# A change to a kernel

A Trainium2 kernel in Tile. Each change is traced through the code before it is run; then its result is given, and at the end why.

## The inputs

From the reference program:

~~~python
kernel_name = 'mk_gnn_ffn_d2_gnn_r16_b8f389'
~~~

The reference program's inputs, by name, type and shape:

~~~text
x: float32 [3125, 256]
src: int32 [100000]
dst: int32 [100000]
edge_weight: float32 [100000]
L0_gnn_weight: float32 [5, 256, 256]
L0_gnn_w_ih: float32 [768, 256]
L0_gnn_w_hh: float32 [768, 256]
L0_gnn_b_ih: float32 [768]
L0_gnn_b_hh: float32 [768]
L0_ffn_W1: float32 [256, 1024]
L0_ffn_b1: float32 [1024]
L0_ffn_Wg: float32 [1024, 8]
L0_ffn_bg: float32 [8]
L0_ffn_Wd: float32 [8, 1024, 256]
L0_ffn_bd: float32 [8, 256]
L1_gnn_W: float32 [8, 256, 32]
L1_gnn_a: float32 [8, 160]
L1_ffn_gate_w: float32 [256, 16]
L1_ffn_gate_b: float32 [16]
L1_ffn_w1: float32 [16, 256, 512]
L1_ffn_b1: float32 [16, 512]
L1_ffn_w2: float32 [16, 512, 256]
L1_ffn_b2: float32 [16, 256]
L1_ffn_gamma: float32 [256]
L1_ffn_beta: float32 [256]
~~~

## The kernel

This version passes the check below. Parts that the changes do not touch are left out, as marked.

~~~python
from contextlib import ExitStack
import concourse.bass as bass
import concourse.tile as tile
from concourse import mybir
from concourse._compat import with_exitstack
F32 = mybir.dt.float32
F32R = mybir.dt.float32r
BF = mybir.dt.bfloat16
I32 = mybir.dt.int32
AF = mybir.ActivationFunctionType
ALU = mybir.AluOpType
AX = mybir.AxisListType
PSUM = bass.MemoryType.PSUM
DRAM = bass.MemoryType.DRAM
SYNC = lambda: mybir.DependencyInfo(mybir.DependencyClass.Sync, mybir.DependencyReason.DATA)
P = 128
# ... lines 17 to 19 left out
NT = 25
NP = NT * P
# ... lines 22 to 24 left out
NCS = 832
NSL = NCS * P
# ... lines 27 to 33 left out
HEADS = 8
HD = D // HEADS
R = D + HEADS
BIG = 1.0e30
GEXP = 8
HID = 1024
KH = HID // P
MT0 = 32
MEXP = 16
# ... lines 43 to 46 left out
NI = 2 * NT
# ... lines 48 to 64 left out
def ln_stats(nc, pool, xt, n):
    st = pool.tile([P, n, 6], F32, name=f"ln_st{n}")
    mv = pool.tile([P, n, 2], F32, name=f"ln_mv{n}")
    rs = pool.tile([P, n], F32, name=f"ln_rs{n}")
# ... lines 69 to 75 left out
def ln_rows(nc, pool, xt, out, n):
    mv, rs = ln_stats(nc, pool, xt, n)
    for t in range(n):
        nc.vector.tensor_scalar(out[:, t], xt[:, t], mv[:, t, 0:1], rs[:, t:t + 1], op0=ALU.subtract, op1=ALU.mult)
def tables(keep,tc,dram,src_c,dst_c,w_c,src_r,tab,rec,ident,loads,first,also):
    nc=tc.nc
    st=ExitStack()
    cp=st.enter_context(tc.tile_pool(name="tc_",bufs=1))
# ... lines 84 to 92 left out
    before=cp.tile([P,P],F32,name="before")
    nc.vector.tensor_scalar(before,ti,0.0,None,op0=ALU.is_gt)
# ... lines 95 to 111 left out
    with tc.tile_pool(name="tp0",bufs=1) as tp:
# ... lines 113 to 147 left out
    wk=st.enter_context(tc.tile_pool(name="twk",bufs=2))
    pa=st.enter_context(tc.tile_pool(name="tpa",bufs=2,space=PSUM))
    ended=[]
    def adjacency():
# ... lines 152 to 158 left out
        def sums(k,same,nxt):
            b=k//8
            if k%8==0: B[b,"s"]=pa.tile([P,16,3],F32,name="sums")
            for i in range(2):
                ops=[(same[j][:,(2+i)*P:(3+i)*P],2*k+j) for j in range(i,2)]
# ... lines 164 to 215 left out
    def onehots(pool,c0,n,na,hi):
        lo=pool.tile([P,n,P],BF,name="lo")
# ... lines 218 to 229 left out
    def counts(first):
        with tc.tile_pool(name="tcn",bufs=3) as cn:
            ops=[]
            for c0 in range(0,NC,8):
                yield
                if c0%16==0: hi=cn.tile([P,16,NT],BF,name="hi")
                lo=onehots(cn,c0,8,5,None if c0%16 else hi)
                yield
                for a in ops: nc.tensor.matmul(*a[:3],start=(a[3]==0),stop=(a[3]==NC-1))
                ops=[(tot,lo[:,i],hi[:,c0%16+i],c0+i) for i in range(8)]
# ... lines 240 to 243 left out
    def bases():
        with tc.tile_pool(name="tb",bufs=1) as tb:
# ... lines 246 to 261 left out
    slot=cp.tile([P,NC],F32,name="slot")
    cnt2=cp.tile([P,NC],F32,name="cnt2")
    f=lambda t: t.rearrange("p n c -> p (n c)")
    def ranks(rk,p1,also):
        def lows(lo,c0,a,b):
            nc.vector.tensor_tensor(lo[:,a:b],niob[:,None,:].to_broadcast([P,b-a,P]),nlo[:,c0+a:c0+b,None].to_broadcast([P,b-a,P]),ALU.is_equal)
        def begin(b):
            c0=b*16
            lo=rk.tile([P,16,P],BF,name="lo"); hi=rk.tile([P,16,NT],BF,name="hi",bufs=3)
# ... lines 271 to 301 left out
        def finish(b,g,ct,hi):
            c0=b*16
# ... lines 304 to 316 left out
        for b in range(NBT):
            c0=b*16
            lo,hi=nxt.pop(0)
# ... lines 320 to 377 left out
    with tc.manual_schedule(engines={mybir.EngineType.PE,mybir.EngineType.DVE}):
        next(pairs,None)
        with gpr, tc.tile_pool(name="gprp",bufs=2,space=PSUM) as prp:
# ... lines 381 to 384 left out
        with tc.tile_pool(name="gno",bufs=2) as pre, tc.tile_pool(name="rwk",bufs=2) as rk, tc.tile_pool(name="tps",bufs=1,space=PSUM) as p1:
# ... lines 386 to 405 left out
class Gated:
    def __init__(self,tc,st,dram,x,wT,wihT,whhT,bih,bhh,ident):
        self.tc,self.st,self.ident=tc,st,ident
# ... lines 409 to 434 left out
    def norms(self,pre,psum):
        nc,hT,Hh,Hl=self.tc.nc,self.hT,self.Hh,self.Hl
        G={}
        def apply(t):
            xt,mv,rs=G[t//5]; i=t%5
# ... lines 440 to 462 left out
    def run(self,tab,order,x1,xn1):
        tc,nc,st,hT,Hh,Hl,vd,ident,x3=self.tc,self.tc.nc,self.st,self.hT,self.Hh,self.Hl,self.vd,self.ident,self.x3
# ... lines 465 to 492 left out
        def make_gates(l,c0,wd,pa):
            cs=slice(c0,c0+wd)
            S={}
# ... lines 496 to 504 left out
            def prod(o,ih,hh):
                ps=pp.tile([P,512],F32,name="pg",bufs=3)
                ops=[]
# ... lines 508 to 530 left out
            def last():
                t0=c0//P; n=(NT if c0+wd>=N else (c0+wd)//P)-t0
                sv=gx.tile([P,4,6],F32,name="sv",bufs=1); mv=gx.tile([P,4,2],F32,name="mv",bufs=1); rs=gx.tile([P,4],F32,name="rs",bufs=1)
# ... lines 534 to 547 left out
                nc.vector.tensor_scalar_add(rs[:,0:n],mv[:,0:n,1],1e-5)
                nc.scalar.activation(rs[:,0:n],rs[:,0:n],AF.Sqrt)
                nc.vector.reciprocal(rs[:,0:n],rs[:,0:n])
                for i in range(0,n,2):
                    m=min(2,n-i)
                    o=gx.tile([P,512],F32,name="d")[:,0:m*D].rearrange("p (m d) -> p m d",m=m)
                    for j in range(m):
                        nc.vector.tensor_scalar(o[:,j],xr[i//2][:,j],mv[:,i+j,0:1],rs[:,i+j:i+j+1],op0=ALU.subtract,op1=ALU.mult)
                    nc.gpsimd.dma_start(xn13[:,t0+i:t0+i+m],o)
                    yield
            def gen():
# ... lines 559 to 562 left out
                for j in range(KF):
                    r,d=S["new",j]
# ... lines 565 to 569 left out
        def advance(n=1):
            for _ in range(n):
                while live:
                    try: next(live[0]); break
                    except StopIteration: live.pop(0)
        for l in range(LAYERS):
            wv=weights(vd[l])
            for ci,(c0,wd) in enumerate(CH):
                cs=slice(c0,c0+wd)
                pa=[pp.tile([P,512],F32,name=f"pa{j}") for j in range(KF)]
                for t0,nb in BL:
# ... lines 581 to 586 left out
                    nc.scalar.copy(ah,af)
                    nc.vector.tensor_tensor(at,af,ah.bitcast(F32),ALU.subtract)
                    for i in range(nb):
                        s=t0+i
                        if l and ci==0 and s%2==0:
# ... lines 592 to 598 left out
                if ci==0:
                    while live: advance()
                    split(nc,*V,wv)
                live.append(make_gates(l,c0,wd,pa))
        while live: advance()
class Dispatch:
    def __init__(self,tc,name,pool,dram,E,SC,TC,MT,spare):
# ... lines 606 to 608 left out
        self.xid=dram.tile([NK*P*P,1],I32,name=f"xid{name}")
# ... lines 610 to 614 left out
        self.before=pool.tile([P,P],BF,name=f"be{name}")
        nc.vector.tensor_scalar(self.before,ti,0.0,None,op0=ALU.is_gt)
        self.ones=pool.tile([P,P],BF,name=f"on{name}"); nc.vector.memset(self.ones,1.0)
# ... lines 618 to 622 left out
    def add(self,fw,pp,oh,ids):
        nc,tc,E=self.tc.nc,self.tc,self.E
        n=oh.shape[1]; bc=[P,n,E]
        ob=fw.tile([P,8,E],BF,name="ob")[:,0:n]; nc.vector.tensor_copy(ob,oh)
# ... lines 627 to 629 left out
        nc.tensor.matmul(f(pr[:,1]),self.ones,f(ob),start=True,stop=True)
        at=fw.tile([P,8,E],F32,name="at")[:,0:n]
        nc.vector.tensor_tensor(at,pr[:,0],self.off[:,None,:].to_broadcast(bc),ALU.add)
# ... lines 633 to 646 left out
    def finish(self,fa,pp,pool):
# ... lines 648 to 667 left out
        nc.vector.tensor_tensor(ge,mf[:,:,None].to_broadcast(bm),inc[:,None,0:E-1].to_broadcast(bm),ALU.is_ge)
        ef=fa.tile([P,MT],F32,name="ef"); nc.vector.tensor_reduce(ef,ge,AX.X,ALU.add)
        eid=pool.tile([P,MT],I32,name=f"eid{self.name}"); nc.vector.tensor_copy(eid,ef)
        nc.vector.tensor_mul(ge,ge,nf[:,None,0:E-1].to_broadcast(bm))
        jf=fa.tile([P,MT],F32,name="jf"); nc.vector.tensor_reduce(jf,ge,AX.X,ALU.add)
        nc.vector.tensor_sub(jf,mf,jf)
        col=fa.tile([P,MT],F32,name="col")
        nc.vector.tensor_scalar(jf,jf,float(TC),None,op0=ALU.mult)
        nc.vector.scalar_tensor_tensor(col,ef,float(SC),jf,op0=ALU.mult,op1=ALU.add)
# ... lines 677 to 680 left out
        nc.vector.tensor_sub(own,own,col)
        nc.vector.tensor_mul(own,own,far)
        nc.vector.tensor_add(col,col,own)
        cc=fa.tile([P,MT,TC],F32,name="cc")
        for c in range(TC): nc.vector.tensor_scalar(cc[:,:,c],col,float(c),None,op0=ALU.add)
        ps=pp.tile([P,MT*TC],F32,name="pi_",bufs=1)
        for k in range(NK):
            o=fa.tile([P,MT*TC],F32,name="oc",bufs=2)
            nc.vector.tensor_scalar(o,cc.rearrange("p m c -> p (m c)"),pf[:,k:k+1],None,op0=ALU.is_equal)
# ... lines 690 to 693 left out
def ffn0(tc,xn,W1,b1,Wg,bg,Wd,bd,yt,pall,ident,down,dram,beside):
# ... lines 695 to 697 left out
    hd=dram.tile([NP,HID],F32,name="hd")
    xn3=xn.rearrange("(t p) d -> p t d",p=P)
    hd3=hd.rearrange("(t p) d -> p t d",p=P)
    Wdh=fp.tile([P,GEXP,KH,D],F32R,name="Wdh"); Wdl=fp.tile([P,GEXP,KH,D],F32R,name="Wdl")
    with tc.tile_pool(name="f1c",bufs=1,reuse_waits="tile") as fc:
# ... lines 703 to 705 left out
      nc.gpsimd.dma_start(bgb,bg[None,:].to_broadcast([P,GEXP]))
      nc.vector.memset(wg,0.0)
      nc.gpsimd.dma_start(wg[:,:,0:GEXP],Wg.rearrange("(k p) f -> p k f",p=P))
      with tc.tile_pool(name="f1",bufs=2,reuse_waits="tile") as fw, tc.tile_pool(name="f1p",bufs=2,space=PSUM,reuse_waits="tile") as pp:
# ... lines 710 to 713 left out
        dp=Dispatch(tc,"f0",fp,dram,GEXP,25,1,MT0,NP)
# ... lines 715 to 720 left out
        def experts():
# ... lines 722 to 727 left out
            nc.scalar.copy(bh,bt); nc.vector.tensor_copy(bdr[0:32],bh[0:32])
# ... lines 729 to 740 left out
        def rest(t0,nt,wd,HT,lg,g0):
# ... lines 742 to 745 left out
            ls=fw.tile([P,256],F32,name="ls"); nc.scalar.copy(ls[:,0:wd],pl[:,0:wd])
            yield
            for i in range(nt):
                hr=fw.tile([P,HID],F32,name="hr")
                for h in range(2):
                    ps=pp.tile([P,512],F32,name="th",bufs=2)
                    for o in range(4): nc.tensor.transpose(ps[:,o*P:(o+1)*P],HT[:,h*4+o,i*P:(i+1)*P],ident)
# ... lines 753 to 755 left out
                if i==0:
                    for q in range(nt): nc.tensor.transpose(pl[:,256+q*P:256+(q+1)*P],ls[:,q*P:(q+1)*P],ident)
                    nc.vector.tensor_reduce(lg[:,t0-g0:t0-g0+nt],pl[:,256:256+wd].rearrange("p (t j e) -> p t e j",j=4,e=32)[:,:,0:GEXP],AX.X,ALU.add)
        def picks(g0,gn,lg):
            bc=[P,gn,GEXP]
            nc.vector.tensor_add(lg,lg,bgb[:,None,:].to_broadcast(bc))
            tp=fw.tile([P,8],F32,name="top")[:,0:gn]
            nc.vector.tensor_reduce(tp,lg,AX.X,ALU.max)
            nc.vector.tensor_sub(lg,lg,tp[:,:,None].to_broadcast(bc))
            nc.scalar.activation(lg,lg,AF.Exp)
            nc.vector.tensor_reduce(tp,lg,AX.X,ALU.add)
            nc.vector.reciprocal(tp,tp)
            nc.vector.tensor_mul(lg,lg,tp[:,:,None].to_broadcast(bc))
# ... lines 769 to 774 left out
        def columns(c):
# ... lines 776 to 780 left out
            for k in range(KF):
                for i in range(nt): nc.tensor.transpose(ps[:,k,i*P:(i+1)*P],xr[:,i,k*P:(k+1)*P],ident)
# ... lines 783 to 786 left out
        for c,(t0,nt,g0,gn) in enumerate(chunks):
# ... lines 788 to 791 left out
            for o in range(KH):
# ... lines 793 to 797 left out
                nc.scalar.activation(HT[:,o,0:wd],ps,AF.Gelu,bias=b1c[:,o:o+1])
                if o: next(tail,None)
                if o in (0,3,6): next(more,None)
# ... lines 801 to 808 left out
    with tc.tile_pool(name="f2a",bufs=1,reuse_waits="tile") as fa, tc.tile_pool(name="f2ap",bufs=1,space=PSUM,reuse_waits="tile") as pp:
# ... lines 810 to 812 left out
        nc.vector.tensor_scalar(oh40,eid[0:BR],rowe,None,op0=ALU.is_equal)
        nc.vector.tensor_scalar_min(idg,ids,float(NP-1))
    ysc=[]
    with tc.tile_pool(name="f2",bufs=2,reuse_waits="tile") as fw, tc.tile_pool(name="f2p",bufs=2,space=PSUM,reuse_waits="tile") as pp:
        aside=beside()
        def rows(m):
            hr=fw.tile([P,HID],F32,name="hr",bufs=4)
            nc.gpsimd.indirect_dma_start(out=hr,out_offset=None,in_=hd[:,:],in_offset=bass.IndirectOffsetOnAxis(ap=idg[:,m:m+1],axis=0))
            Hh=fw.tile([P,KH,P],F32R,name="Hh",bufs=3); Hl=fw.tile([P,KH,P],F32R,name="Hl",bufs=3)
            ps=pp.tile([P,KH,P],F32,name="tp")
            for o in range(KH): nc.tensor.transpose(ps[:,o],hr[:,o*P:(o+1)*P],ident)
# ... lines 824 to 827 left out
        for m in range(MT0):
            Hh,Hl,v=nxt.pop(0)
            if m+1<MT0: nxt.append(rows(m+1))
            next(aside,None); next(aside,None)
            py=pp.tile([P,D],F32,name="py")
            dy=lambda t,k: t[:,bass.ds(v,1),k].rearrange("p a d -> p (a d)")
            nc.tensor.matmul(py,oh40[:,m:m+1].to_broadcast([BR,P]),bdr,start=True,stop=False)
# ... lines 835 to 841 left out
            if ysc: tc.declare_no_dep(q.ins,group="f0y",reason="each place has its own row")
# ... lines 843 to 847 left out
class Nodes:
# ... lines 849 to 852 left out
    def setup(self):
        tc,nc=self.tc,self.tc.nc
        with tc.tile_pool(name="np0",bufs=1,reuse_waits="tile") as pool:
# ... lines 856 to 859 left out
            for i in range(3):
                nc.scalar.dma_start(coef[:,i],self.a[None,:,i*HD:(i+1)*HD].to_broadcast([P,HEADS,HD]))
            nc.scalar.dma_start(self.a5h.rearrange("p (h o) -> p h o",o=HD),self.a[None,:,4*HD:5*HD].to_broadcast([P,HEADS,HD]))
# ... lines 863 to 875 left out
    def run(self,x1,yt,ysc,pall,x2,tab_d,hs_hi,hs_lo,ident):
# ... lines 877 to 879 left out
        with tc.tile_pool(name="n1",bufs=2,reuse_waits="tile") as fw, tc.tile_pool(name="n1p",bufs=3,space=PSUM,reuse_waits="tile") as pp:
            def rows(t0,n):
# ... lines 882 to 888 left out
                mv,rs=ln_stats(nc,fw,x,n)
                nb=fw.tile([P,5],F32,name="nb")
                nc.vector.scalar_tensor_tensor(nb[:,0:n],mv[:,:,0],-1.0,rs,op0=ALU.mult,op1=ALU.mult)
                xn=fw.tile([P,5,D],F32,name="xn")
                for t in range(n):
                    nc.scalar.activation(xn[:,t],x[:,t],AF.Identity,bias=nb[:,t:t+1],scale=rs[:,t:t+1])
                return xn
            G=[(0,1),(1,2),(3,3)]+[(t0,min(5,NT-t0)) for t0 in range(6,NT,5)]
            tiles=[]; X={}
            for g,(t0,n) in enumerate(G): tiles+=[(g,t0,n,t) for t in range(n)]
            def columns(g,t0,n,t):
                if t==0 and g+1<len(G): X[g+1]=rows(*G[g+1])
                ps=pp.tile([P,KF,P],F32,name="tp")
                for k in range(KF): nc.tensor.transpose(ps[:,k],X[g][:,t,k*P:(k+1)*P],ident)
# ... lines 903 to 907 left out
            for i,(g,t0,n,t) in enumerate(tiles):
                xh,xl=nxt
                if i+1<len(tiles): nxt=columns(*tiles[i+1])
                if t==0: row=fw.tile([P,5,R],F32,name="row")
# ... lines 912 to 916 left out
                h=row[:,t,0:D]; s=t0+t
                nc.scalar.copy(h,ph[:,0:D])
                nc.scalar.copy(hs_hi[:,s,0:D],h)
# ... lines 920 to 923 left out
                q=fw.tile([P,HEADS],F32,name="q")
                nc.vector.tensor_reduce(q,pc.rearrange("p (h o) -> p h o",o=HD),AX.X,ALU.add)
                nc.vector.tensor_add(row[:,t,D:R],ph[:,D:R],q)
                ns=fw.tile([P,HEADS],F32,name="ns")
                nc.vector.scalar_tensor_tensor(ns,ph[:,R:R+HEADS],-1.0,q,op0=ALU.mult,op1=ALU.subtract)
                split(nc,hs_hi[:,s,D:R],hs_lo[:,s,D:R],ns)
                if t==n-1: nc.sync.dma_start(td3[:,t0:t0+n],row[:,0:n])
NG = NCS // 2
# ... lines 932 to 937 stand in the diff
        self.tc,self.dram=tc,dram
        iota_p=cp.tile([P,1],F32,name="iota_p")
        it_i=cp.tile([P,1],I32,name="it_i")
        nc.gpsimd.iota(it_i,pattern=[[0,1]],base=0,channel_multiplier=1)
        nc.vector.tensor_copy(iota_p,it_i)
        self.niota_p=cp.tile([P,1],F32,name="niota_p"); nc.vector.tensor_scalar(self.niota_p,iota_p,-1.0,None,op0=ALU.mult)
        row_i=cp.tile([P,P],I32,name="row_i")
        nc.gpsimd.iota(row_i,pattern=[[1,P]],base=0,channel_multiplier=0)
        iota_r=cp.tile([P,P],F32,name="iota_r")
        nc.vector.tensor_copy(iota_r,row_i)
        ones=cp.tile([1,8],F32,name="ones8"); nc.vector.memset(ones,1.0)
        wa=cp.tile([P,2,2,4,32],F32,name="wa")
        self.acol=cp.tile([P,2,2],F32,name="acol"); self.hsel=cp.tile([P,4],F32,name="hsel"); self.g1_a=g1_a
        self.iota_p,self.iota_r,self.ones,self.wa=iota_p,iota_r,ones,wa
        self.c0r=cp.tile([1,NB],F32,name="c0r")
    def weights(self):
        nc,wa,iota_p,g1_a=self.tc.nc,self.wa,self.iota_p,self.g1_a
# ... lines 955 to 961 left out
        for h in range(4):
            nc.vector.tensor_scalar(hsel[:,h:h+1],iota_p,float(h*HD),None,op0=ALU.is_ge)
        for h in range(3):
            nc.vector.tensor_sub(hsel[:,h:h+1],hsel[:,h:h+1],hsel[:,h+1:h+2])
        for kind in range(2):
            for half in range(2):
                for q in range(4):
                    nc.vector.tensor_scalar(wa[:,kind,half,q,8*q+4*half:8*q+4*half+4],hsel,acol[:,kind,half:half+1],None,op0=ALU.mult)
    def setup(self,keep,rec,recw,ident):
# ... lines 971 to 977 stand in the diff
        cbl=dram.tile([NCS],F32,name="cbl")
        ohl=dram.tile([NB,2,P],F32,name="ohl")
        self.til,self.lol,self.rsl,self.esl,self.cfl,self.cbl,self.ohl=til,lol,rsl,esl,cfl,cbl,ohl
        with tc.tile_pool(name="ep",bufs=1,reuse_waits="tile") as ep, tc.tile_pool(name="epp",bufs=2,space=PSUM,reuse_waits="tile") as epp:
            rc=ep.tile([P,NCS],I32,name="rc")
            q=nc.sync.dma_start(rc,rec.rearrange("(p c) t -> p (c t)",p=P))
            for j in recw: tc.add_manual_dep(q.ins,j.name,SYNC(),reason="the edges by source")
            yield
            srf=ep.tile([P,NCS],F32,name="srf")
            self.dsti=keep.tile([P,NCS],I32,name="dsti"); self.lof=keep.tile([P,NCS],F32,name="lof")
            nc.vector.tensor_single_scalar(self.dsti,rc,(1<<SH)-1,op=ALU.bitwise_and)
            lof=self.lof
            self.sources(rc,srf,lof)
            edge=ep.tile([1,P],F32,name="edge_"); nc.vector.memset(edge,-5.0)
            nc.sync.dma_start(lin[None,0:P],edge)
            nc.sync.dma_start(lin[None,NSL+P:NSL+2*P],edge)
            for dst,srct,off in ((lin,srf,P),(lol,lof,0)):
                for b in range(0,NCS,P):
# ... lines 996 to 1002 stand in the diff
        with tc.tile_pool(name="eq",bufs=1,reuse_waits="tile") as ep:
            Q=104; S8=NCS//Q
            cur=ep.tile([Q,S8,P],F32,name="cur")
            nc.sync.dma_start(cur,lin[P:P+NSL].rearrange("(q s p) -> q s p",s=S8,p=P))
            for shift,lt,ct in ((-1,rsl,cfl),(1,esl,cbl)):
                oth=ep.tile([Q,S8,P],F32,name="oth")
                nc.sync.dma_start(oth,lin[P+shift:P+shift+NSL].rearrange("(q s p) -> q s p",s=S8,p=P))
                f=oth
                nc.vector.tensor_tensor(f,cur,oth,ALU.not_equal)
                nc.vector.tensor_scalar_mul(f,f,-BIG)
                lv=lt.rearrange("b (j q h) p -> j q b h p",j=4,q=4)
                for s8 in range(S8):
                    for hf in range(2):
                        nc.sync.dma_start(lv[s8%4,hf*2+s8//4],f[hf::2,s8,None,:].to_broadcast([NB,HEADS,P]))
                    yield
# ... lines 1018 to 1025 stand in the diff
            nc.sync.dma_start(ohl[:,:,:],oh2)
            nc.sync.dma_start(c0r,rsl[:,0,0:1].rearrange("b s -> s b"))
            nc.vector.tensor_scalar(c0r,c0r,0.0,None,op0=ALU.is_equal)
            tf=ep.tile([1,NG],F32,name="tf")
            nc.sync.dma_start(tf,lin[P:P+NSL].rearrange("(g s) -> g s",s=2*P)[:,0:1].rearrange("g s -> s g"))
            nc.vector.tensor_scalar_min(tf,tf,float(NP-1))
            tid=ep.tile([1,NG],I32,name='tid'); nc.vector.tensor_copy(tid,tf)
            nc.vector.tensor_single_scalar(tid,tid,7,op=ALU.logical_shift_right)
            nc.sync.dma_start(til[:,:],tid)
    def sources(self,rc,srf,lof):
# ... lines 1036 to 1039 left out
        nc.vector.tensor_copy(lof,rc)
        neg=rc.bitcast(F32)
        nc.vector.tensor_scalar(neg,srf,float(NP),-1000.0,op0=ALU.is_ge,op1=ALU.mult)
        nc.vector.tensor_add(lof,lof,neg)
    def run(self,rec,tab_d,hs_hi,hs_lo,acc,ident):
        tc,nc,iota_p,iota_r,ones,wa,c0r=self.tc,self.tc.nc,self.iota_p,self.iota_r,self.ones,self.wa,self.c0r
        til,lol,rsl,esl,cfl,cbl,ohl=self.til,self.lol,self.rsl,self.esl,self.cfl,self.cbl,self.ohl
        st=ExitStack()
        cp=st.enter_context(tc.tile_pool(name="ec",bufs=1,reuse_waits="tile"))
        dsti,lof=self.dsti,self.lof
        hdp=st.enter_context(tc.tile_pool(name="hdp",bufs=11,reuse_waits="tile"))
        wk=st.enter_context(tc.tile_pool(name="wk",bufs=2,reuse_waits="tile"))
# ... lines 1052 to 1056 left out
        QC=4
        nc.gpsimd.memset(acc,0.0)
        carry0=cp.tile([1,HEADS,17],F32,name="carry0"); nc.vector.memset(carry0,-BIG)
        blk={}
        perm=lambda ap: ap.rearrange("o (j q h) -> o h q j",j=4,q=4)
        hqj=lambda ap: ap.rearrange("o h (q j) -> o h q j",q=4)
        def loads(k):
            b=blk[k]={"hd":[],"lt":[],"ohT":[],"oh":[],"ab":{},"df":{},"v":{}}
            for nm,l in (("rs",rsl),("es",esl)):
                t=wk.tile([P,P],F32,name=nm,bufs=3)
                nc.sync.dma_start(t,l[k])
                b[nm]=t
            b["cf"]=wk.tile([1,HEADS,17],F32,name="cf",bufs=3)
            b["cb"]=wk.tile([1,HEADS,17],F32,name="cb",bufs=3)
            nc.vector.memset(b["cf"][:,:,0],-BIG)
            nc.vector.memset(b["cb"][:,:,16],-BIG)
            nc.sync.dma_start(b["cf"][:,:,1:17],cfl[None,None,k*BC:(k+1)*BC].to_broadcast([1,HEADS,BC]))
            nc.sync.dma_start(b["cb"][:,:,0:16],cbl[None,None,k*BC:(k+1)*BC].to_broadcast([1,HEADS,BC]))
            b["tid"]=wk.tile([1,GB],I32,name="tid_",bufs=4)
            nc.sync.dma_start(b["tid"],til[:,k*GB:(k+1)*GB])
            if k:
                b["oh1"]=wk.tile([1,2,P],F32,name="oh1",bufs=3)
                nc.sync.dma_start(b["oh1"],ohl[k-1:k])
            b["l32"]=wk.tile([P,4,4,HEADS],F32,name="l32")
        def gathers(k,s):
            b=blk[k]
            t=hdp.tile([P,QC,R],F32,name="hd")
            for c in range(QC):
# ... lines 1085 to 1099 stand in the diff
        def a_hs(k,g):
            b=blk[k]; s,gl=divmod(g,2)
            v=b["v"].pop(g)
            hp=ps_h.tile([P,2,512],F32,name="hp")
            for c in range(2):
                l=b["ohT"][s][:,(gl*2+c)*P:(gl*2+c+1)*P]
                nc.tensor.matmul(hp[:,c,0:R],l,hs_hi[:,bass.ds(v,1)].rearrange("p a r -> p (a r)"),start=True,stop=False)
                nc.tensor.matmul(hp[:,c,0:R],l,hs_lo[:,bass.ds(v,1)].rearrange("p a r -> p (a r)"),start=False,stop=True)
            df=b["df"][g]=wk.tile([P,2,R],F32,name="df",bufs=3)
            nc.vector.tensor_tensor(df,b["hd"][s][:,gl*2:gl*2+2],hp[:,:,0:R],ALU.subtract)
        def a_t(k,g):
            b=blk[k]; df=b["df"].pop(g); s,gl=divmod(g,2)
            dT=ps_t.tile([P,2,2,P],F32,name="dT")
            for c in range(2):
                for half in range(2):
                    nc.tensor.transpose(dT[:,half,c],df[:,c,half*P:(half+1)*P],ident)
            ab=b["ab"][g]=wk.tile([P,2,2,2,P],F32,name="ab",bufs=3)
            nc.scalar.activation(ab[:,0],dT,AF.Abs)
            nc.scalar.activation(ab[:,1],dT,AF.Square)
            nc.scalar.copy(b["l32"][:,gl*2:gl*2+2,s],df[:,:,D:R])
        def a_red(k,q):
            b=blk[k]
            if q==0: b["al"]=ps_a.tile([P,P],F32,name="al")
            al=b["al"]
            for kind in range(2):
                for half in range(2):
                    for j in range(4):
# ... lines 1127 to 1143 stand in the diff
                nc.tensor.matmul(al[32*j:32*j+32,:],b["l32"][:,j].rearrange("p q h -> p (q h)"),ident,start=False,stop=True,
                    tile_position=(0,32*j),skip_group_check=True)
# ... lines 1146 to 1151 stand in the diff
            nc.vector.tensor_tensor_scan(mf,b["rs"],alpha,-BIG,op0=ALU.add,op1=ALU.max)
            yield
            m=ps_m.tile([P,512],F32,name="pm")
# ... lines 1155 to 1198 stand in the diff
            if k:
                b["sc"]=wk.tile([P,HEADS],F32,name="sc")
                nc.scalar.copy(b["sc"],m[:,136:144])
            yield
        def c_start(k):
            if k:
                u=nc.vector.value_load(blk[k-1]["tid"][0:1,GB-1:GB],min_val=0,max_val=NT-1)
                a=acc[:,bass.ds(u,1),0:D].rearrange("p a (h o) -> p (a h) o",o=HD)
                nc.vector.tensor_tensor(a,a,blk[k]["sc"][:,:,None].to_broadcast([P,HEADS,HD]),ALU.mult)
# ... lines 1208 to 1233 stand in the diff
            b=blk[k]
            u=nc.vector.value_load(b["tid"][0:1,g:g+1],min_val=0,max_val=NT-1)
            a=acc[:,bass.ds(u,1)].rearrange("p a r -> p (a r)")
            nc.vector.tensor_tensor(a,a,b["ag"],ALU.add)
        LAG=2*GB
        def at(f,t,n=GB):
            if 0<=t<NB*n: f(*divmod(t,n))
        with tc.manual_schedule(engines={mybir.EngineType.PE,mybir.EngineType.DVE,mybir.EngineType.Activation}):
            part=iter(())
            for t in range(NB*GB+LAG+1):
                k,g=divmod(t,GB); q=t//2
                if t==0:
                    loads(0); loads(1)
                    for i in range(2): at(gathers,i,4)
                    rows(0,0); rows(0,1); a_id(0,0)
# ... lines 1249 to 1266 stand in the diff
                    at(c_oh,c//2+1,4); at(c_lo,c//2,4)
        st.close()
def ffn1(ctx,tc,x3,xn,y0,gw,gb,w1,b1,w2,b2,gamma,beta,out,ident,down,dram):
    nc=tc.nc
    st=ExitStack()
    fp=st.enter_context(tc.tile_pool(name="qp",bufs=1,reuse_waits="tile"))
    xnd=dram.tile([NP,D],F32,name="xnd"); xnd3=xnd.rearrange("(t p) d -> p t d",p=P)
    yt=dram.tile([2*NP+MT1*TS,D],F32,name="yt1"); yt3=yt[0:2*NP,:].rearrange("(k t p) d -> p k t d",p=P,k=2)
    gam=fp.tile([P,D],F32,name="gam"); bet=fp.tile([P,D],F32,name="bet")
    nc.scalar.dma_start(gam,gamma[None,:].to_broadcast([P,D])); nc.scalar.dma_start(bet,beta[None,:].to_broadcast([P,D]))
# ... lines 1277 to 1281 left out
    fc=st.enter_context(tc.tile_pool(name="qc",bufs=1,reuse_waits="tile"))
    with tc.tile_pool(name="qw",bufs=2,reuse_waits="tile") as fw:
        gwt=fc.tile([P,KF,32],F32,name="gwt"); nc.vector.memset(gwt,0.0); nc.scalar.dma_start(gwt[:,:,0:MEXP],gw.rearrange("(k p) f -> p k f",p=P))
        gbb=fc.tile([P,MEXP],F32,name="gbb"); nc.scalar.dma_start(gbb,gb[None,:].to_broadcast([P,MEXP]))
# ... lines 1286 to 1288 left out
        before=fc.tile([P,P],BF,name="be1"); nc.vector.tensor_scalar(before,ti,0.0,None,op0=ALU.is_gt)
        ones=fc.tile([P,P],BF,name="on1"); nc.vector.memset(ones,1.0)
# ... lines 1291 to 1298 left out
        with tc.tile_pool(name="qp1",bufs=2,space=PSUM,reuse_waits="tile") as pp:
            bc=[P,NT,MEXP]
            lg=fw.tile(bc,F32,name="lg",bufs=1)
            for runs in ([(0,4),(4,4),(8,4),(12,4)],[(16,3),(19,3),(22,3)]):
# ... lines 1303 to 1305 left out
                for t0,n in runs:
                    xT=fw.tile([P,KF,4*P],F32,name="xT",bufs=4)
                    for k in range(KF):
                        ps=pp.tile([P,4*P],F32,name="tp")
                        for i in range(n): nc.tensor.transpose(ps[:,i*P:(i+1)*P],xn[:,t0+i,k*P:(k+1)*P],ident)
                        if k: nc.vector.tensor_copy(xT[:,k,0:n*P],ps[:,0:n*P])
                        else: nc.scalar.copy(xT[:,k,0:n*P],ps[:,0:n*P])
# ... lines 1313 to 1316 left out
                ls=fw.tile([P,4*P],F32,name="ls"); nc.scalar.copy(ls[0:R,0:n0*P],pl[0:R,0:n0*P])
                for i in range(n0):
                    ps=pp.tile([P,4*P],F32,name="tp")
                    nc.tensor.transpose(ps[:,0:R],ls[0:R,i*P:(i+1)*P],ident[0:R,0:R])
                    t0=runs[0][0]+i
                    nc.vector.tensor_tensor(lg[:,t0:t0+n0*(len(runs)-1)+1:n0],ps[:,0:R].rearrange("p (j e) -> p j e",e=32)[:,:,0:MEXP],
                        gbb[:,None,:].to_broadcast([P,len(runs),MEXP]),ALU.add)
            oh1,m1=first_max(nc,fc,"fa",lg,down,NT,MEXP)
            nc.vector.scalar_tensor_tensor(lg,oh1,-BIG,lg,op0=ALU.mult,op1=ALU.add)
            oh2,m2=first_max(nc,fc,"fb",lg,down,NT,MEXP)
            ob=fw.tile([P,NI,MEXP],BF,name="ob",bufs=1)
            nc.scalar.copy(ob[:,0:NT],oh1); nc.scalar.copy(ob[:,NT:NI],oh2)
# ... lines 1329 to 1333 left out
            for h in range(2):
                nc.tensor.matmul(f(pr[h]),before,f(ob[:,h*HF:(h+1)*HF]),start=True,stop=True)
                nc.tensor.matmul(f(pr[2+h]),ones,f(ob[:,h*HF:(h+1)*HF]),start=True,stop=True)
                nc.scalar.copy(cum[:,:,1+h*HF:1+(h+1)*HF].rearrange("p e t -> p t e"),pr[2+h])
# ... lines 1338 to 1348 left out
            nc.vector.tensor_tensor(acc,acc,exc[:,:,None].to_broadcast([P,MEXP,NI+1]),ALU.add)
# ... lines 1350 to 1358 left out
            hi=fw.tile([P,NI],F32,name="hi",bufs=1); lo=fw.tile([P,NI],F32,name="lo1",bufs=1)
            nc.vector.tensor_copy(hi,hi_i); nc.vector.tensor_copy(lo,sli)
            pid=pp.tile([P,NS],F32,name="pl",bufs=1)
            for c0 in range(0,NI,10):
                ol=fw.tile([P,10,P],F32,name="ol"); orr=fw.tile([P,10,NS],F32,name="orr")
                nc.vector.tensor_tensor(ol,iof[:,None,:].to_broadcast([P,10,P]),lo[:,c0:c0+10,None].to_broadcast([P,10,P]),ALU.is_equal)
                nc.vector.tensor_tensor(orr,iof[:,None,0:NS].to_broadcast([P,10,NS]),hi[:,c0:c0+10,None].to_broadcast([P,10,NS]),ALU.is_equal)
                for i in range(10):
                    c=c0+i
                    nc.scalar.activation(orr[:,i],orr[:,i],AF.Copy,scale=pick[:,c:c+1])
                    nc.tensor.matmul(pid,ol[:,i],orr[:,i],start=(c==0),stop=(c==NI-1))
            v=fw.tile([P,NS],F32,name="v1",bufs=1); nc.vector.tensor_copy(v,pid)
            em=fw.tile([P,NS],F32,name="em",bufs=1); nc.vector.tensor_single_scalar(em,v,0.0,op=ALU.is_equal)
# ... lines 1372 to 1378 left out
            nc.vector.tensor_tensor(ge,iof[:,0:MT1,None].to_broadcast(bm),inc[:,None,0:MEXP-1].to_broadcast(bm),ALU.is_ge)
# ... lines 1380 to 1382 left out
            nc.vector.tensor_scalar(oe,ef[0:MEXP],iop[0:MEXP],None,op0=ALU.is_equal)
# ... lines 1384 to 1387 left out
    with tc.tile_pool(name="q2",bufs=2,reuse_waits="tile") as fw, tc.tile_pool(name="q2p",bufs=2,space=PSUM,reuse_waits="tile") as pp:
        def front(m):
# ... lines 1390 to 1400 left out
            for k in range(KF):
                for i in range(2): nc.tensor.transpose(ps[:,k,i*P:(i+1)*P],xs[:,i,k*P:(k+1)*P],ident)
# ... lines 1403 to 1406 left out
        nc.scalar.activation(e,e,AF.Exp)
# ... lines 1408 to 1411 left out
        nc.vector.tensor_mul(oh1,oh1,gs[:,0,:,None].to_broadcast(bc))
        nc.vector.tensor_mul(oh2,oh2,gs[:,1,:,None].to_broadcast(bc))
        nc.vector.tensor_add(gt,oh1,oh2)
        def bias(t):
            pb=pp.tile([P,512],F32,name="pb",bufs=1)
            nc.tensor.transpose(pb[0:MEXP,256:256+P],gt[:,t],ident)
            gT=fw.tile([MEXP,P],F32,name="gT"); nc.scalar.copy(gT,pb[0:MEXP,256:256+P])
# ... lines 1419 to 1421 left out
        for m in range(MT1):
            wh1,wl1,wh2,wl2,xh,xl=nxt
            Hh=fw.tile([P,KM,TS],F32R,name="Hh"); Hl=fw.tile([P,KM,TS],F32R,name="Hl")
            for o in range(KM):
# ... lines 1426 to 1431 left out
                nc.scalar.activation(hr[:,o%2],ps[:,o%2],AF.Relu,bias=b1s[:,m,o:o+1])
# ... lines 1433 to 1436 left out
            py=pp.tile([P,2,D],F32,name="py")
# ... lines 1438 to 1444 left out
            for i in range(2):
                q=nc.gpsimd.indirect_dma_start(out=yt[:,:],out_offset=bass.IndirectOffsetOnAxis(ap=idy[:,2*m+i:2*m+i+1],axis=0),in_=y[:,i],in_offset=None)
                if ysc: tc.declare_no_dep(q.ins,group="f1y",reason="each place has its own row")
                tc.add_to_no_dep_group("f1y",q.ins)
                ysc.append(q.ins)
            if m<NT:
                t=m
                bias(t)
                nc.gpsimd.tensor_tensor(x3[:,t],x3[:,t],bet,ALU.add)
    with tc.tile_pool(name="q3",bufs=2,reuse_waits="tile") as fw:
        for t0 in range(0,NT,5):
# ... lines 1456 to 1459 left out
            sta=fw.tile([P,5,6],F32,name="sta"); mv=fw.tile([P,5,2],F32,name="mv1"); rs=fw.tile([P,5],F32,name="rs1"); nb=fw.tile([P,5],F32,name="nb")
# ... lines 1461 to 1465 left out
            nc.vector.tensor_scalar_add(rs,mv[:,:,1],1e-5)
            nc.scalar.activation(rs,rs,AF.Sqrt)
            nc.vector.reciprocal(rs,rs)
            nc.vector.scalar_tensor_tensor(nb,mv[:,:,0],-1.0,rs,op0=ALU.mult,op1=ALU.mult)
            o=fw.tile([P,5,D],F32,name="o")
            for i in range(5):
                t=t0+i
                nc.scalar.activation(o[:,i],y0[:,t],AF.Identity,bias=nb[:,i:i+1],scale=rs[:,i:i+1])
# ... lines 1474 to 1488 left out
):
    nc=tc.nc
    ctx.enter_context(nc.allow_non_contiguous_dma(reason="weights by feature tile"))
    dram=ctx.enter_context(tc.tile_pool(name="dram",bufs=1,space=DRAM))
    tab=dram.tile([PAIRS+4*P,1],F32,name="tab")
    rec=dram.tile([NSL,1],I32,name="rec")
    x1=dram.tile([NP,D],F32,name="x1"); xn1=dram.tile([NP,D],F32,name="xn1"); x2=dram.tile([NP,D],F32,name="x2")
    yt0=dram.tile([NP+2*P*P,D],F32,name="yt0")
    tab_d=dram.tile([NP,R],F32,name="tab_d")
    cst=ctx.enter_context(tc.tile_pool(name="cst",bufs=1))
    ident=cst.tile([P,P],F32,name="ident"); down=cst.tile([P,MEXP],F32,name="down")
    di=cst.tile([P,P],I32,name="di")
    nc.gpsimd.iota(di,pattern=[[1,P]],base=0,channel_multiplier=-1)
    nc.vector.tensor_scalar(ident,di,0.0,None,op0=ALU.is_equal)
# ... lines 1503 to 1505 left out
    with ExitStack() as st:
# ... lines 1507 to 1509 left out
        gated=Gated(tc,gst,dram,x,g0_wT,g0_wihT,g0_whhT,g0_bih,g0_bhh,ident)
        order,recw=tables(keep,tc,dram,src_c,dst_c,w_c,src_r,tab,rec,ident,gated.loads,gated.products,gated.norms)
# ... lines 1512 to 1514 left out
    nodes=Nodes(tc,ek,g1_W,g1_a); edges=Edges(tc,ek,dram,g1_a)
    def beside():
        yield from nodes.setup()
        er=ctx.enter_context(tc.tile_pool(name="er",bufs=1,side="right",reuse_waits="tile"))
        yield from edges.setup(er,rec,recw,ident)
        edges.weights()
    ysc=ffn0(tc,xn1,f0_W1,f0_b1,f0_Wg,f0_bg,f0_Wd,f0_bd,yt0,pall,ident,down,dram,beside)
    acc=ctx.enter_context(tc.tile_pool(name="acc_",bufs=1,reuse_waits="tile")).tile([P,NT,R],F32,name="acc")
    with tc.tile_pool(name="hs_",bufs=1,reuse_waits="tile") as hp:
        hs_hi=hp.tile([P,NT,R],F32R,name="hs_hi"); hs_lo=hp.tile([P,NT,R],F32R,name="hs_lo")
        nodes.run(x1,yt0,ysc,pall,x2,tab_d,hs_hi,hs_lo,ident)
        edges.run(rec,tab_d,hs_hi,hs_lo,acc,ident)
# ... lines 1527 to 1530 left out
    with tc.tile_pool(name="x3w",bufs=2,reuse_waits="tile") as fw:
        rs=fw.tile([P,NT,HEADS],F32,name="rs3",bufs=1)
        nc.vector.tensor_scalar_add(rs,acc[:,:,D:R],1e-16)
        nc.vector.reciprocal(rs,rs)
        for t0 in range(0,NT,5):
            for t in range(t0,t0+5):
                a=acc[:,t,0:D]
                nc.vector.tensor_tensor(a.rearrange("p (h o) -> p h o",o=HD),a.rearrange("p (h o) -> p h o",o=HD),rs[:,t,:,None].to_broadcast([P,HEADS,HD]),ALU.mult)
# ... lines 1539 to 1542 left out
            for t in range(5):
                nc.scalar.activation(xn[:,t0+t],x3[:,t0+t],AF.Identity,bias=nb[:,t:t+1],scale=r[:,t:t+1])
    ffn1(ctx,tc,x3,xn,acc[:,:,0:D],f1_gw,f1_gb,f1_w1,f1_b1,f1_w2,f1_b2,f1_gamma,f1_beta,out,ident,down,dram)
_INS = [
    "x", "src", "src_row", "dst", "edge_weight",
# ... lines 1548 to 1554 left out
def kernel(**inputs):
# ... lines 1556 to 1568 left out
    a["dst"] = columns(a["dst"], NP - 1)
# ... lines 1570 to 1586 left out
~~~

## The check

Each version is built for the chip and then run in the instruction-level simulator with its race detector on. The run must end, and the outputs must be finite and agree with the reference within bounds. A version can fail by a data race, a semaphore race, a deadlock, NaN or inf, wrong values, a read of memory that it has not written, or a refusal by the build. The simulator fills memory that was never written with NaN and refuses most reads of bytes that still belong to an earlier tile. Tile gives a tile its slot at its first write; tiles of one tag take their slots in the order in which the code first writes them, while other ready work may be reordered; a deadlock over slots is found when the kernel is built. The race detector takes semaphore waits and drains, with what follows from them, as order. Queue order serves between TensorE's matmuls and transposes, except in the row-tile case below; on another engine it does not order a compute instruction's write after an earlier compute instruction's read, whatever the distance. It also counts as data races, when nothing orders them, two engines on one PSUM bank and 32-partition quadrant, reads included; two matmuls from different row tiles of one tiling mode into one bank and quadrant; and two Pool instructions in which different Q7 cores both read or both write the same 16 partitions, the cores being counted from each operand's start partition. A wait on an engine's compute instruction covers its earlier compute instructions. Most reads of SBUF or PSUM bytes last written under another tensor's name are refused, padding included.

## Change 1, to the kernel above

~~~diff
--- before.py
+++ after.py
@@ -932,6 +932,8 @@
 BC = 16
 NB = NCS // BC
 GB = BC // 2
+RD = ()
+HY = (0, 1, 2, 3)
 class Edges:
     def __init__(self,tc,pool,dram,g1_a):
         nc=tc.nc; cp=pool
@@ -971,7 +973,7 @@
         tc,nc,dram,iota_r,c0r=self.tc,self.tc.nc,self.dram,self.iota_r,self.c0r
         til=dram.tile([1,NG],I32,name="til")
         lin=dram.tile([NSL+2*P],F32,name="lin")
-        lol=dram.tile([NSL],F32,name="lol")
+        lol=dram.tile([NSL],BF,name="lol")
         rsl=dram.tile([NB,P,P],F32,name="rsl")
         esl=dram.tile([NB,P,P],F32,name="esl")
         cfl=dram.tile([NCS],F32,name="cfl")
@@ -996,7 +998,7 @@
                     n=min(P,NCS-b)
                     ps=epp.tile([P,P],F32,name="tp0")
                     nc.tensor.transpose(ps[0:n,:],srct[:,b:b+n],ident)
-                    rw=ep.tile([P,P],F32,name="rw",bufs=3)
+                    rw=ep.tile([P,P],BF if dst is lol else F32,name="rwl" if dst is lol else "rw",bufs=3)
                     nc.scalar.copy(rw[0:n,:],ps[0:n,:])
                     nc.sync.dma_start(dst[off+b*P:off+(b+n)*P].rearrange("(a b) -> a b",b=P),rw[0:n,:])
                     yield
@@ -1018,8 +1020,9 @@
                 m=ep.tile([Q,S8],F32,name="m_",bufs=2)
                 nc.vector.tensor_reduce(m,f,AX.X,ALU.min)
                 nc.sync.dma_start(ct.rearrange("(q s) -> q s",s=S8),m)
-            lastc=ep.tile([NB,1],F32,name="lastc")
-            nc.sync.dma_start(lastc,lol.rearrange("(b s) -> b s",b=NB)[:,BC*P-1:BC*P])
+            lastb=ep.tile([NB,1],BF,name="lastb"); lastc=ep.tile([NB,1],F32,name="lastc")
+            nc.sync.dma_start(lastb,lol.rearrange("(b s) -> b s",b=NB)[:,BC*P-1:BC*P])
+            nc.vector.tensor_copy(lastc,lastb)
             oh2=ep.tile([NB,2,P],F32,name="oh2")
             nc.vector.tensor_scalar(oh2[:,0],iota_r[0:NB],lastc,None,op0=ALU.is_equal)
             nc.vector.tensor_scalar(oh2[:,1],iota_r[0:NB],lastc,None,op0=ALU.not_equal)
@@ -1085,15 +1088,18 @@
                 nc.gpsimd.indirect_dma_start(out=t[:,c],out_offset=None,in_=tab_d[:,:],
                     in_offset=bass.IndirectOffsetOnAxis(ap=dsti[:,k*BC+s*QC+c:k*BC+s*QC+c+1],axis=0))
             b["hd"].append(t)
-            lt=wk.tile([P,QC*P],F32,name="loT",bufs=4)
+            lt=wk.tile([P,QC*P],BF,name="loT",bufs=4)
             nc.sync.dma_start(lt,lol[None,(k*BC+s*QC)*P:(k*BC+(s+1)*QC)*P].to_broadcast([P,QC*P]))
             b["lt"].append(lt)
         def rows(k,s):
             b=blk[k]
             o=wk.tile([P,QC*P],F32R,name="ohT",bufs=4)
             lt=b["lt"][s]
-            nc.scalar.activation(lt,lt,AF.Abs,bias=self.niota_p)
-            nc.scalar.activation(o,lt,AF.Relu,bias=1.0,scale=-1.0)
+            if s in RD:
+                nc.vector.tensor_scalar(o,lt,iota_p[:,0:1],None,op0=ALU.is_equal)
+            else:
+                nc.scalar.activation(lt,lt,AF.Abs,bias=self.niota_p)
+                nc.scalar.activation(o,lt,AF.Relu,bias=1.0,scale=-1.0)
             b["ohT"].append(o)
         def a_id(k,g):
             blk[k]["v"][g]=nc.tensor.value_load(blk[k]["tid"][0:1,g:g+1],min_val=0,max_val=NT-1)
@@ -1127,17 +1133,8 @@
                         ab=b["ab"][q*2+j//2]
                         nc.tensor.matmul(al[32*j:32*j+32,:],wa[:,kind,half,q],ab[:,kind,half,j%2],
                             start=(q==0 and kind==0 and half==0),stop=False,tile_position=(0,32*j),skip_group_check=True)
-        def spread(row):
-            r=wk.tile([1,P],F32,name="rowm")
-            nc.scalar.copy(perm(r),hqj(row))
-            return r
-        def col(m,c0,r):
-            nc.tensor.matmul(m[:,c0:c0+1],r,ones[:,0:1],start=True,stop=True)
-            t=wk.tile([P,1],F32,name="colm")
-            nc.scalar.copy(t,m[:,c0:c0+1])
-            return t
         def maxima(k):
-            b=blk[k]; al=b["al"]; m=None
+            b=blk[k]; al=b["al"]
             rv=lambda t: t.rearrange("o h c -> o (h c)")[:,::-1]
             fl=lambda t: t.rearrange("o h c -> o (h c)")
             for j in range(4):
@@ -1146,6 +1143,7 @@
             yield
             t=wk.tile([P,P],F32,name="t02")
             nc.scalar.activation(t,al,AF.Copy,scale=0.2)
+            yield
             alpha=wk.tile([P,P],F32,name="alpha")
             nc.vector.tensor_tensor(alpha,t,al,ALU.max)
             mf=wk.tile([P,P],F32,name="mf")
@@ -1155,44 +1153,51 @@
             nc.tensor.matmul(m[0:1,0:P],mf[:,P-1:P],ident,start=True,stop=True)
             yield
             d1=wk.tile([1,HEADS,17],F32,name="d1")
-            nc.vector.tensor_copy(d1[:,:,0],(blk[k-1]["S"] if k else carry0)[:,:,16])
             nc.scalar.copy(hqj(d1[:,:,1:17]),perm(m[0:1,0:P]))
+            nc.scalar.copy(d1[:,:,0],(blk[k-1]["S"] if k else carry0)[:,:,16])
+            yield
             S=b["S"]=wk.tile([1,HEADS,17],F32,name="S",bufs=3)
             nc.vector.tensor_tensor_scan(fl(S),fl(b["cf"]),fl(d1),-BIG,op0=ALU.add,op1=ALU.max)
-            r=spread(S[:,:,0:16])
-            yield
-            ci=col(m,128,r)
+            yield
+            r=wk.tile([1,P],F32,name="rowm")
+            nc.scalar.copy(perm(r),hqj(S[:,:,0:16]))
+            yield
+            nc.tensor.matmul(m[:,128:129],r,ones[:,0:1],start=True,stop=True)
             yield
             mf2=wk.tile([P,P],F32,name="mf2")
-            nc.vector.tensor_tensor_scan(mf2,b["rs"],alpha,ci,op0=ALU.add,op1=ALU.max)
+            nc.vector.tensor_tensor_scan(mf2,b["rs"],alpha,m[:,128:129],op0=ALU.add,op1=ALU.max)
             mb=wk.tile([P,P],F32,name="mb")
             nc.vector.tensor_tensor_scan(mb[:,::-1],b["es"][:,::-1],mf2[:,::-1],-BIG,op0=ALU.add,op1=ALU.max)
             yield
             nc.tensor.matmul(m[0:1,256:256+P],mb[:,0:1],ident,start=True,stop=True)
             yield
             d2=wk.tile([1,HEADS,17],F32,name="d2")
-            nc.vector.memset(d2[:,:,16],-BIG)
+            nc.gpsimd.memset(d2[:,:,16],-BIG)
             nc.scalar.copy(hqj(d2[:,:,0:16]),perm(m[0:1,256:256+P]))
+            yield
             U=wk.tile([1,HEADS,17],F32,name="U")
             nc.vector.tensor_tensor_scan(rv(U),rv(b["cb"]),rv(d2),-BIG,op0=ALU.add,op1=ALU.max)
-            r=spread(U[:,:,1:17])
             if k:
                 fr=wk.tile([1,HEADS],F32,name="fr")
                 nc.vector.tensor_sub(fr,S[:,:,0],U[:,:,0])
-                nc.scalar.activation(fr,fr,AF.Exp,scale=c0r[:,k:k+1])
-            yield
-            ci=col(m,129,r)
+            yield
+            r=wk.tile([1,P],F32,name="rowm")
+            nc.scalar.copy(perm(r),hqj(U[:,:,1:17]))
+            if k: nc.scalar.activation(fr,fr,AF.Exp,scale=c0r[:,k:k+1])
+            yield
+            nc.tensor.matmul(m[:,129:130],r,ones[:,0:1],start=True,stop=True)
             yield
             mm=wk.tile([P,P],F32,name="mm")
-            nc.vector.tensor_tensor_scan(mm[:,::-1],b["es"][:,::-1],mf2[:,::-1],ci,op0=ALU.add,op1=ALU.max)
+            nc.vector.tensor_tensor_scan(mm[:,::-1],b["es"][:,::-1],mf2[:,::-1],m[:,129:130],op0=ALU.add,op1=ALU.max)
             nc.vector.tensor_sub(mm,alpha,mm)
+            yield
             ew=wk.tile([P,P],F32,name="ew")
             nc.scalar.activation(ew,mm,AF.Exp)
             yield
-            nc.tensor.transpose(m[:,384:512],ew,ident)
             if k:
                 nc.tensor.matmul(m[:,136:144],b["oh1"][:,0],fr,start=True,stop=False)
                 nc.tensor.matmul(m[:,136:144],b["oh1"][:,1],ones,start=False,stop=True)
+            nc.tensor.transpose(m[:,384:512],ew,ident)
             yield
             for q in range(4):
                 nc.scalar.copy(b["hd"][q][:,:,D:R],m[:,384:512].rearrange("p (j q h) -> p q j h",j=4,q=4)[:,q])
@@ -1208,26 +1213,28 @@
                 a=acc[:,bass.ds(u,1),D:R].rearrange("p a h -> p (a h)")
                 nc.vector.tensor_tensor(a,a,blk[k]["sc"],ALU.mult)
         def c_oh(k,s):
-            o=[wk.tile([P,2,P],ty,name=f"ohs{i}",bufs=2) for i,ty in ((0,F32),(1,F32R))]
+            o=[wk.tile([P,2,P],ty,name=f"ohs{i}{ty}",bufs=2-i) for i,ty in ((0,F32),(1,F32R if s in HY else F32))]
             for i in range(2):
                 c0=k*BC+s*QC+2*i
-                nc.vector.tensor_tensor(o[i],iota_r[:,None,:].to_broadcast([P,2,P]),lof[:,c0:c0+2,None].to_broadcast([P,2,P]),ALU.is_equal)
+                for c in range(2): nc.vector.tensor_scalar(o[i][:,c],iota_r,lof[:,c0+c:c0+c+1],None,op0=ALU.is_equal)
             blk[k]["oh"].append(o)
         def c_w(k,s):
             h=blk[k]["hd"][s]
             f=h[:,:,0:D].rearrange("p c (h o) -> p c h o",o=HD)
             nc.vector.tensor_tensor(f,f,h[:,:,D:R,None].to_broadcast([P,QC,HEADS,HD]),ALU.mult)
         def c_hi(k,s):
+            if s not in HY: return
             b=blk[k]
             b["hi"]=wk.tile([P,2,R],F32R,name="whi"); b["lo"]=wk.tile([P,2,R],F32R,name="wlo",bufs=1)
             nc.scalar.copy(b["hi"],b["hd"][s][:,2:4])
         def c_lo(k,s):
+            if s not in HY: return
             b=blk[k]
             nc.vector.tensor_tensor(b["lo"],b["hd"][s][:,2:4],b["hi"].bitcast(F32),ALU.subtract)
         def c_mm(k,g):
             b=blk[k]; s,gl=divmod(g,2)
             ag=b["ag"]=ps_g.tile([P,R],F32,name="ag")
-            ops=[(c,v) for c in range(2) for v in ((b["hi"][:,c],b["lo"][:,c]) if gl else (b["hd"][s][:,c],))]
+            ops=[(c,v) for c in range(2) for v in ((b["hi"][:,c],b["lo"][:,c]) if gl and s in HY else (b["hd"][s][:,c],))]
             for n,(c,v) in enumerate(ops):
                 nc.tensor.matmul(ag,b["oh"][s][gl][:,c],v,start=(n==0),stop=(n==len(ops)-1))
         def c_add(k,g):
@@ -1249,18 +1256,18 @@
                 elif g==0 and k+1<NB: loads(k+1)
                 if t%2==0: at(gathers,q+2,4)
                 c=t-LAG
+                next(part,None)
                 at(c_add,c-1)
                 if c>=0 and g==0 and c<NB*GB: c_start(c//GB)
-                if g in (2,7): next(part,None)
                 at(a_hs,t)
-                if 2<g<7: next(part,None)
+                next(part,None)
                 if c%2==0: at(c_hi,c//2,4)
                 at(a_t,t-1)
                 if t%2 and t>=3: at(a_red,q-1,4)
                 at(a_id,t+1)
                 at(c_mm,c)
                 if g==1 and 0<k<=NB: part=maxima(k-1)
-                if g>0: next(part,None)
+                next(part,None)
                 if t%2: at(rows,q+2,4)
                 if c%2: at(c_w,c//2+1,4)
                 else:
~~~

### Trace

1. The hunks, in order.
 - `RD = ()`, `HY = (0, 1, 2, 3)`: constants indexed by s.
 - `lol` in DRAM goes from F32 to BF.
 - The staging tile becomes tag `rwl` (BF) for lol and stays `rw` (F32) for lin, 3 slots each.
 - `lastb` (BF) is loaded by DMA, and `lastc` is copied from it on VectorE.
 - `loT` goes to BF, 4 slots. `rows` gains a branch on RD.
 - `spread` and `col` go; `maxima` is cut into more steps, with scan seeds read from PSUM `m` at columns 128 and 129, and one memset moved to gpsimd.
 - `c_oh`: tags `ohs{i}{ty}`, with `bufs=2-i`, and two `tensor_scalar` per tile.
 - `c_hi`, `c_lo` and `c_mm` gain tests of HY.
 - The main loop calls `next(part,None)` three times in every trip.

2. Is BF exact enough for lof? The values are 0..127, exact in 8 significant bits. Edges with `srf>=NP` get -1000 added, so about -1000..-873, and rounding there moves them by at most 2. In `rows`, |lt-p| is an integer up to 127 for real edges, exact in the in-place BF write. For the others it is far above 1, so Relu(1-x) gives 0. SBUF `lof` stays F32 for `c_oh`. The question closes on `o,lt,AF.Relu,bias=1.0,scale=-1.0`.

3. DMA dtypes: `rwl` BF to lol BF, lol BF to `loT` BF, lol BF to `lastb` BF, all on nc.sync. No cast occurs, which matters because the Trainium skill's DMA page gives casts to GpSimd alone. `lin` still takes an F32 `rw`. `lastc` is written by `tensor_copy(lastc,lastb)` before both compares read it. Closed.

4. RD is empty, so the `tensor_scalar` branch of `rows` is never traced and the two activations remain. HY holds all four s, so `c_hi` and `c_lo` never return early and `c_mm` always uses hi/lo for gl=1. The arithmetic is the former one.

5. `maxima`, steps counted by yields: al, t02, mf, matmul, d1, S, rowm, matmul, mf2/mb, matmul, d2, U, rowm, matmul, mm, ew, matmuls with transpose, copies with sc. That is 18. The generator is made at g=1 before the third `next`: 1 call there, 15 in g=2..6, 3 in g=7, so 19 by the third call of g=7. The weights in `hd[:,:,D:R]` are therefore written before `c_w` for s=0 of that block, which falls at c=-1 relative to the block, t=8k+7, after the third call. Enough calls, closed.

6. New operands in `maxima`. `m[:,128:129]` is a PSUM pointer scalar for VectorE; the scan's tensors `rs`, `alpha`, `es`, `mf2` lie in SBUF, and the limit of one PSUM tensor input does not count pointer scalars. The start partition is 0 everywhere. `nc.gpsimd.memset(d2[:,:,16],-BIG)` writes SBUF; d2 columns 0..15 come from ScalarE, so the scan finds all 17 columns written. `d1` likewise: column 0 and 1..16, both by ScalarE. In `m`, the group at 136:144 opens and stops before the transpose at 384:512 begins, so the clearing of the bank's bits breaks no open sum. Closed.

7. Slots in `c_oh`. Before, `bufs=2` for both. Now `bufs=2-i` gives `ohs0...` two slots and `ohs1...` one slot. HY holds every s, so `ty` for i=1 is always F32R and all ohs1 tiles share one tag with one slot. Can the next ohs1 be written before the former is finished with? In the main loop:
 `if c%2: at(c_w,c//2+1,4)` / `else:` / `at(c_oh,c//2+1,4); at(c_lo,c//2,4)`.
 Line 1267 follows the `else:` of line 1266 directly, so nothing is left out between them.

8. By hand, with LAG=16.
 - t=14, c=-2: c//2+1=0, so `c_oh(0,0)` writes ohs0 slot A and the only ohs1 slot. `c_lo` gets -1 and is skipped.
 - t=16, c=0: `c_hi(0,0)` writes whi on ScalarE. `c_mm(0,0)` has gl=0 and reads `oh[0][0]` and hd only. At the end, `c_oh(0,1)` writes ohs0 slot B, then wants ohs1. Its slot still belongs to ohs1 of s=0. After it in the code comes `c_lo(0,0)`, which writes wlo.
 - t=17, c=1: `c_mm(0,1)` has s=0, gl=1 and reads `b["oh"][0][1]`, that is ohs1 of s=0, with `b["hi"]` and `b["lo"]`.

9. The waits: the ohs1 write for s=1 (VectorE) needs the slot freed by `c_mm(0,1)` (TensorE). That matmul needs `b["lo"]`, written by `c_lo(0,0)` (VectorE). `c_lo(0,0)` stands behind the ohs1 write on VectorE. This is a cycle of three, unless VectorE can take `c_lo` first.

10. Can it? The loop is inside `tc.manual_schedule(engines={mybir.EngineType.PE,mybir.EngineType.DVE,mybir.EngineType.Activation})`, which names VectorE and TensorE, so their instructions keep the order of the code. `c_lo` is a plain `nc.vector.tensor_tensor`, with no freedom of engine. The Trainium skill's PSUM page also gives a strict FIFO for that queue, so nothing passes the blocked write at run time. Could another tile free the slot? The tag's only earlier tile is that of s=0, and its only gl=1 reader is `c_mm(0,1)`.

11. Does the same occur elsewhere? A middle trip, c=2s: `c_oh(s+1)` waits for `c_mm` at c=2s+1, which waits for `c_lo(s)` behind it. Every even c repeats it. `wlo` with one slot is harmless: its reader at c=2s+1 precedes the write at c=2s+2. `ohs0` with two slots is harmless too, since `c_mm` for gl=0 of s-1 ran at c=2s-2.

12. Space: `loT` shrinks by 4 x 1024 bytes per partition and ohs1 by 1024; `rwl` adds 3 x 256 in a setup pool. No suspicion there.

13. Weighing: numerics, dtypes, PSUM use and step counts hold. The single ohs1 slot closes a cycle on the first pass at c=0, on every schedule that keeps VectorE in code order, and it is met when slots are assigned in the build. The forecast is a deadlock between `c_oh(0,1)`, `c_mm(0,1)` and `c_lo(0,0)`.

Verdict before the run: it deadlocks (chance of passing: 4 in 100).

### Result

The version deadlocked.

~~~text
DeadlockException: Deadlock detected!
Tile tid__41348 (needed by I-41349, InstDMACopy from kernel.py::1079) is waiting for a slot of tag 'tid_' (without tag= or offset=, a tile's tag is its name) of pool 'wk' (bufs=4); all of that tag's slots are held by tid__40013, tid__40026, tid__40398, tid__40800.
Tile oh1_41350 (needed by I-41351, InstDMACopy from kernel.py::1082) is waiting for a slot of tag 'oh1' (without tag= or offset=, a tile's tag is its name) of pool 'wk' (bufs=3); all of that tag's slots are held by oh1_40028, oh1_40400, oh1_40802.
Tile hd_40922 (needed by I-40925, InstDMACopy from kernel.py::1088) is waiting for a slot of tag 'hd' (without tag= or offset=, a tile's tag is its name) of pool 'hdp' (bufs=11); all of that tag's slots are held by hd_40031, hd_40046, hd_40076, hd_40135, hd_40220, hd_40304, hd_40403, hd_40491, hd_40591, hd_40688, hd_40805.
Tile rs_41338 (needed by I-41339, InstDMACopy from kernel.py::1070) is waiting for a slot of tag 'rs' (without tag= or offset=, a tile's tag is its name) of pool 'wk' (bufs=3); all of that tag's slots are held by rs_40016, rs_40388, rs_40790.
Tile d2_42268 (needed by I-42269, InstMemset from kernel.py::1175) is waiting for a slot of tag 'd2' (without tag= or offset=, a tile's tag is its name) of pool 'wk' (bufs=2); all of that tag's slots are held by d2_41130, d2_41699.
Tile es_41340 (needed by I-41341, InstDMACopy from kernel.py::1070) is waiting for a slot of tag 'es' (without tag= or offset=, a tile's tag is its name) of pool 'wk' (bufs=3); all of that tag's slots are held by es_40018, es_40390, es_40792.
Tile cf_41342 (needed by I-41346, InstDMACopy from kernel.py::1076) is waiting for a slot of tag 'cf' (without tag= or offset=, a tile's tag is its name) of pool 'wk' (bufs=3); all of that tag's slots are held by cf_40020, cf_40392, cf_40794.
[cut]
~~~

## Trying a fix

Step 9 already found this fault. The printed waits for `tid_`, `oh1`, `hd` (11 slots), `rs`, `d2`, `es` and `cf` fit work halted behind that cycle; the message is cut before any `ohs1` line. Swapping `c_oh` with `c_lo` would not suffice, so `ohs1` needs a second slot.

~~~diff
--- before.py
+++ after.py
@@ -1214,5 +1214,5 @@
                 nc.vector.tensor_tensor(a,a,blk[k]["sc"],ALU.mult)
         def c_oh(k,s):
-            o=[wk.tile([P,2,P],ty,name=f"ohs{i}{ty}",bufs=2-i) for i,ty in ((0,F32),(1,F32R if s in HY else F32))]
+            o=[wk.tile([P,2,P],ty,name=f"ohs{i}{ty}",bufs=2) for i,ty in ((0,F32),(1,F32R if s in HY else F32))]
             for i in range(2):
                 c0=k*BC+s*QC+2*i
~~~

With two slots, `c_oh` at even c takes the `ohs1` slot whose last reader was `c_mm` at c-1, already earlier in code, so the cycle is gone. The slot costs 1024 bytes per partition against 4096 saved by `loT`. Remaining risks are a second deadlock in the cut text, space for `rwl` in the setup pool, and the new PSUM seeds or Pool memset. The recounted slots of `maxima` hold, so passing is likely. Chance of passing: 86 in 100.

The patched version passed the check.

The run confirms that two slots for `ohs1` end the deadlock, and none of the feared further faults showed; the patched version was not run on a chip. It cures the fault and adds no wait, giving up only the cut to `bufs=2-i` and its 1024 bytes. "Swapping `c_oh` with `c_lo` would not suffice" was not tried: the printed lines do not settle it, as the slots of `ag` are left out. "The recounted slots of `maxima` hold" also rests on lines not printed: the trace counted the resumptions of `maxima`, and the line that opens the pool of `m` is left out.

## Why change 1 failed

A tag's next tile may be written only after the last use of the tile whose slot it takes; under `manual_schedule` the instructions that lead to that use must not stand behind the write on its own engine, if that is an engine whose order is kept. The rule comes from Tile's slot order and the code. Before the change `bufs=2` protected these lines: the write for s+1 waited only for `c_mm` of s-1, at c=2s-1, earlier in code.

On a chip. The build stops while the instructions are being ordered, so no program exists and nothing reaches a chip.

The trace in hindsight. Steps 7 to 10 decided it. Recounted, step 5's 18 resumptions and 19 calls hold, as do step 12's 4 x 1024, 1024 and 3 x 256 bytes. Step 2's "0..127" rests on the left-out head of `sources`. The patched version keeps the BF rows, PSUM seeds, gpsimd memset and three `next` calls, so those doubts closed as the trace said, as far as the check sees. The part of the message that is printed shows no ohs tile, so step 13's named trio was inferred; the passing run, which changed that tag's slots alone, bears it out.

To carry over. When a change cuts a tag's `bufs` under a manual schedule, find whether the last use of the former tile, or an instruction which that use needs, directly or through other engines, stands behind the next tile's first write on an engine whose order is kept. A last use that is merely later in code, on another engine, and needs nothing behind that write is no deadlock.
